# A change to a kernel

A Trainium2 kernel in raw Bass. Each change is traced through the code before it is run; then its result is given, and at the end why.

## The inputs

The reference program's inputs, by name, type and shape:

~~~text
x: float32 [32, 128, 1024]
ctx_4096: float32 [32, 128, 1024]
L0_xattn_Wq: float32 [128, 128]
L0_xattn_bq: float32 [128]
L0_xattn_Wk: float32 [128, 128]
L0_xattn_bk: float32 [128]
L0_xattn_Wv: float32 [128, 128]
L0_xattn_bv: float32 [128]
L0_xattn_Wo: float32 [128, 128]
L0_xattn_bo: float32 [128]
L0_xattn_gn_w: float32 [128]
L0_xattn_gn_b: float32 [128]
L1_xattn_Wq: float32 [1024, 1024]
L1_xattn_Aq: float32 [1024, 16]
L1_xattn_Bq: float32 [16, 1024]
L1_xattn_Wk: float32 [1024, 256]
L1_xattn_Ak: float32 [1024, 16]
L1_xattn_Bk: float32 [16, 256]
L1_xattn_Wv: float32 [1024, 256]
L1_xattn_Av: float32 [1024, 16]
L1_xattn_Bv: float32 [16, 256]
L1_xattn_Wo: float32 [1024, 1024]
L1_xattn_Ao: float32 [1024, 16]
L1_xattn_Bo: float32 [16, 1024]
~~~

## The kernel

This version passes the check below. Parts that the changes do not touch are left out, as marked.

~~~python
from contextlib import ExitStack
import concourse.bass as bass
from concourse import mybir
F32 = mybir.dt.float32
F32R = mybir.dt.float32r
BF16 = mybir.dt.bfloat16
ALU = mybir.AluOpType
ACT = mybir.ActivationFunctionType
AX_X = mybir.AxisListType.X
P = 128
BANK = 512
DMA = 16
def xattn_two_layers(nc, x, ctx_4096, Wq0, bq0, Wk0, bk0, Wv0, bv0, Wo0, bo0, gn_w, gn_b,
                     Wq, Aq, Bq, Wk, Ak, Bk, Wv, Av, Bv, Wo, Ao, Bo, out):
    B, E, L = x.shape
    HID = Wq.shape[1]
    KV = Wk.shape[1]
    R = Aq.shape[1]
    NC = HID // P
# ... lines 20 to 24 left out
    GQ = P // HD
    NQ = NKV // GQ
# ... lines 27 to 29 left out
    GB = 4
    NG = B // GB
    PAIRS = B // 2
    PRODUCTS = 7
    LORA_SCALE = 32.0 / 16.0
    SCORE0 = float(E) ** -0.5
# ... lines 36 to 39 left out
    with ExitStack() as ctx:
# ... lines 41 to 51 left out
        def scratch(name, shape, dt=F32):
            return nc.dram_tensor(name, shape, dt, kind="Internal").ap()
# ... lines 54 to 65 left out
        y_in, yT, x_in = [None, None], [None, None], [None, None]
        y_in[0] = sb("y_in0", [P, L])
        yT[0] = sb("yT0", [P, NC, 2, P], F32R)
        x_in[0] = sb("x_in0", [P, L])
        y_in[1] = sb("y_in1", [P, L])
        x_in[1] = sb("x_in1", [P, L])
        yT[1] = sb("yT1", [P, NC, 2, P], F32R)
        x_hi = sb("x_hi", [P, L], F32R)
# ... lines 74 to 79 left out
        lora_aT = {m: sb(f"lora_aT_{m}", [P, HID], F32R) for m in ("kv", "o")}
        lora_b = {m: sb(f"lora_b_{m}", [P, lora_cols[m]], F32R) for m in ("kv", "o")}
        lora_a, lora_a3, lora_b3 = {}, {}, {}
# ... lines 83 to 91 left out
        bqk = sb("bqk", [P, 2, P])
        score_bias = sb("score_bias", [P, P])
        columns = sb("columns", [P, 5])
        bq_col, bv_col, bo_col, gnw_col, gnb_col = (columns[:, i:i + 1] for i in range(5))
        bq_scaled = sb("bq_scaled", [P, 1])
# ... lines 97 to 99 left out
        gram = sb("gram", [P, P])
        t1 = sb("t1", [P, P])
        s_bq = sb("s_bq", [P, P])
        att = sb("att", [P, P])
        n1 = sb("n1", [P, P])
        mix = sb("mix", [P, P])
# ... lines 106 to 109 left out
        xbias, mv, st, dev, nm, st2, ve, rstd, gsc, gbi = (
# ... lines 111 to 174 left out
        def f32(ap):
            return ap.bitcast(F32)
        wqT0, wkT0, woT0 = (w0T[:, i, :] for i in range(3))
        S = {n: ctx.enter_context(nc.semaphore(n)) for n in (
# ... lines 179 to 183 left out
            "yT_mm", "yT_hi", "yT_lo", "ysum", "gram_mm", "gram_m", "gram_h", "gram_turn", "gram", "t1_mm", "t1", "sbq",
            "s_mm", "s_sb", "s_max", "s_neg", "s_exp", "s_rec", "att", "n1_mm", "n1", "mix_mm",
            "mix", "mix_hi", "mix_lo", "xbias", "x_hi", "x_lo", "mx_mm", "bn", "agg", "st",
            "st1_mm", "dev", "nm", "st2", "st2_mm", "ve", "pow", "gsc", "gbi", "h", "kv_mm",
            "kv", "kv_keys", "kT_mm", "kT_hi", "kT", "h_out0", "h_out1", "kv_out0", "kv_out1", "stack_ones",
# ... lines 189 to 195 left out
        CONST = {n: i + 1 for i, n in enumerate((
            "zero_kv", "ident_zero", "mask_zero", "ident", "above", "mask", "ones", "avg", "zero_q", "zero_o"))}
        units = [("kv", c, 0) for c in range(NC)]
        units += [("q", c, half) for c in range(NC) for half in range(2)]
        units += [("o", *of) for c in range(GROUP) for of in ((c, 0), (c, 1), (c + GROUP, 1), (c + GROUP, 0))]
        N_UNITS = len(units)
        FIRST_Q, FIRST_O = NC, NC + 2 * NC
        def units_of(b):
            if b == 0:
                return ()
            if b < 3:
                return (FIRST_Q + b - 1,)
            return (FIRST_Q + 2, FIRST_Q + 3) if b == 3 else (FIRST_Q + b,)
        def raw_of(n):
            return (n - FIRST_Q) % 2
        def raw_in(n):
            if n < FIRST_O:
                return DMA * ((n - FIRST_Q) // 2 + 1)
            return DMA * NC + DMA * GQ * ((n - FIRST_O) // 2 + 1)
        def raw_piece(n):
            return wkv_raw[:, units[n][1], :] if n < FIRST_Q else w_raw[raw_of(n)][:]
        def prep_parts(n):
            m, c, half = units[n]
            raw = raw_piece(n)
            if m == "kv":
                return raw, wkv_hi[:, c, :], wkv_lo[:, c, :]
            hi, lo = (wq[:, half * GROUP:(half + 1) * GROUP, part, c, :].rearrange(
                "p j (g d) -> p g j d", g=GQ) for part in range(2))
            return raw.rearrange("p (g j d) -> p g j d", g=GQ, j=GROUP), hi, lo
        def raw_out(n):
            return DMA * ((n - FIRST_O) // 2 + 1)
# ... lines 227 to 246 stand in the diff
        small_freed = {key: small_uses[i - 2][1:] for i, (key, _, _) in enumerate(small_uses) if i >= 2}
        QUERY_SLOTS = 4 * NC * NG
        STEP = 16
        END = QUERY_SLOTS + STEP * PAIRS
        PRODUCT_SLOTS = {i: (m, part) for m, both in enumerate(((0, 1), (2, 3), (4, 5), (7, 8), (9, 10), (11, 12), (13, 15)))
# ... lines 252 to 260 left out
        for w in range(FIRST_SCORES, END):
# ... lines 262 to 264 left out
            if chunk < len(LOG_GROUPS) and n >= GB * NQ * GROUP * (LOG_GROUPS[chunk][-1] + 1):
# ... lines 266 to 268 left out
                elif i == 0:
                    log_slot[chunk] = w + 7
                    log_steps.add(pair)
            if n == SCORE_UNITS or w < rest:
                continue
# ... lines 274 to 306 left out
        def score_half(n):
            group, of = divmod(n // GQ, GB * NQ)
# ... lines 309 to 323 left out
        READS = 11
# ... lines 325 to 384 left out
        def tensor_program(pe):
# ... lines 386 to 390 left out
            def turn_y(b):
                if b >= B:
                    return
                pe.wait_ge(S[f"y_in{b % 2}"], DMA * (b // 2 + 1))
                if b:
                    pe.wait_ge(S["yT_lo"], 2 * b)
                else:
                    pe.wait_ge(S["const"], CONST["ident"])
                for c in range(NC):
                    m = pe.transpose(banks[0][:, c * P:(c + 1) * P], y_in[b % 2][:, c * P:(c + 1) * P], ident[:])
                    if c % 4 == 3:
                        m.then_inc(S["yT_mm"], 1)
            def stack_lora(m):
                pe.wait_ge(S[f"lora_stack_{m}"], 3)
                for half in range(2):
                    ps = small_bank("lora", m, half)
                    for c in range(4):
                        t = pe.transpose(ps[:, c * P:(c + 1) * P], lora_a3[m][:, 4 * half + c, :], ident[:])
                    t.then_inc(S["lora_turn"], 1)
            def prep_product(n):
                m, c, half = units[n]
                ps = small_bank("prep", n)
                pe.wait_ge(S[f"lora_stack_{m}"], 5)
                pe.wait_ge(S["lora_aT"], LORA_AT[m] + 2)
                pe.matmul(ps, lora_aT[m][:, c * P:(c + 1) * P], lora_b[m][:, half * BANK:(half + 1) * BANK],
                          start=True, stop=True).then_inc(S["prep_mm"], 1)
            def turn_layer0():
                pe.wait_ge(S["w0_in"], 11 * DMA)
                pe.wait_ge(S["const"], CONST["ones"])
                for i in range(3):
                    m = pe.transpose(bank(4)[:, i * P:(i + 1) * P], w0_raw[:, i, :], ident[:])
                m.then_inc(S["w0_turn"], 1)
                for i in range(2):
                    m = pe.matmul(bank(5)[:, i * P:(i + 1) * P], ones_row[:], bias_rows[:, i, :], start=True, stop=True)
                m.then_inc(S["bias_spread"], 1)
            def gram_products(b):
                if b:
                    pe.wait_ge(S["gram_m"], b)
                    pe.wait_ge(S["gram_h"], b)
                for c in range(NC):
                    if c % 4 == 0:
                        pe.wait_ge(S["yT_lo"], 2 * b + c // 4 + 1)
# ... lines 433 to 443 stand in the diff
                        pe.wait_ge(S["yT_lo"], c // 4 + 1)
                        pe.wait_ge(S["wkv_lo_dve" if c % 2 else "wkv_lo_pool"], c // 2 + 1)
                    for part, w in ((0, wkv_hi), (0, wkv_lo), (1, wkv_hi)):
                        first = c == 0 and part == 0 and w is wkv_hi
                        m = pe.matmul(bank(2), yT[b % 2][:, c, part, :], w[:, c, :], start=first,
# ... lines 449 to 451 left out
            def turn_gram(b):
                ps = small_bank("gram", b)
                pe.wait_ge(S["gram_m"], b + 1)
                pe.transpose(ps[:, 0:P], gram_mixed[:], ident[:]).then_inc(S["gram_turn"], 1)
            def mean_product(b):
                ps = small_bank("st1", b)
                pe.wait_ge(S["const"], CONST["avg"])
                pe.wait_ge(S["st"], b + 1)
                pe.matmul(ps[:, 0:1], ones_avg[:], st, start=True, stop=True).then_inc(S["st1_mm"], 1)
            def var_product(b):
                ps = small_bank("st2", b)
                pe.wait_ge(S["st2"], b + 1)
                pe.matmul(ps[:, 0:1], ones_avg[:], st2, start=True, stop=True).then_inc(S["st2_mm"], 1)
            def t1_product(b):
                ps = small_bank("t1", b)
                pe.wait_ge(S["w0T"], 1)
                pe.wait_ge(S["gram"], b + 1)
                pe.matmul(ps[:, 0:P], gram[:], wkT0, start=True, stop=True).then_inc(S["t1_mm"], 1)
            def score_product(b):
                ps = small_bank("s", b)
                pe.wait_ge(S["t1"], b + 1)
                pe.matmul(ps[:, 0:P], wqT0, t1[:], start=True, stop=False)
                pe.wait_ge(S["sbq"], b + 1)
                pe.matmul(ps[:, 0:P], s_bq[:], wkT0, start=False, stop=True).then_inc(S["s_mm"], 1)
            def n1_product(b):
                ps = small_bank("n1", b)
                pe.wait_ge(S["att"], b + 1)
                pe.matmul(ps[:, 0:P], att[:], woT0, start=True, stop=True).then_inc(S["n1_mm"], 1)
            def mix_product(b):
                ps = small_bank("mix", b)
                pe.wait_ge(S["n1"], b + 1)
                pe.matmul(ps[:, 0:P], wv0[:], n1[:], start=True, stop=True)
                pe.matmul(ps[:, P:P + 1], n1[:], bv_col, start=True, stop=True).then_inc(S["mix_mm"], 1)
            def turn_k(b):
                ps = small_bank("kT", b)
                pe.wait_ge(S["kv_keys"], b + 1)
                for c in range(KV // P):
                    m = pe.transpose(ps[:, c * P:(c + 1) * P], kv_sb[b % 2][:, c * P:(c + 1) * P], ident[:])
                m.then_inc(S["kT_mm"], 1)
            def mixed_x(b):
                pe.wait_ge(S["bqk"], 1)
                pe.wait_ge(S["x_lo"], b + 1)
                if b:
                    pe.wait_ge(S["h"], b)
                pe.wait_ge(S["mix_lo"], b + 1)
                for part, xs in ((0, x_hi), (0, x_lo), (1, x_hi)):
                    for half in range(2):
                        m = pe.matmul(bank(4 + half), mix_split[:, part, :], xs[:, half * BANK:(half + 1) * BANK],
                                      start=part == 0 and xs is x_hi, stop=part == 1)
                m.then_inc(S["mx_mm"], 1)
            def turn_h(i):
# ... lines 503 to 508 left out
                else:
                    pe.wait_ge(S["kv"], B)
# ... lines 511 to 542 left out
            def project_o(pair, m, part):
                done = READS * pair
                if part == 0:
# ... lines 546 to 548 left out
                    if m == 0:
                        if pair:
                            pe.wait_ge(S["o"], done - 4)
                        else:
                            pe.wait_ge(S["hT_lo"], 2 * B)
                    elif m == 1:
                        if pair:
                            pe.wait_ge(S["o"], done - 1)
                        else:
                            pe.wait_ge(S["q_lo"], NC * NG - 1)
                    elif m == 2:
                        if pair:
                            pe.wait_ge(S["o"], done)
                        else:
                            pe.wait_ge(S["q_lo"], NC * NG)
                    elif m == 3:
                        pe.wait_ge(S["o"], done + 2)
                    elif m < 6:
                        pe.wait_ge(S["o"], done + 3)
                    else:
                        pe.wait_ge(S["o"], done + 6)
# ... lines 570 to 575 left out
            def scores(n):
                k, g = divmod(n, GQ)
                place = score_place[n]
                if n == 0:
                    pe.wait_ge(S["h"], B)
                    pe.wait_ge(S["kT"], B)
                    pe.wait_ge(S["ve"], B)
# ... lines 583 to 630 left out
                m.then_inc(S["pv_mm"], 1)
            turn_y(0)
            stack_lora("kv")
            prep_product(0)
            for n in range(NC):
                if n + 1 < NC:
# ... lines 637 to 659 stand in the diff
                if last:
                    turn_h(0)
                kv_products(b, (5,))
                n1_product(b)
                if last:
                    turn_h(1)
                kv_products(b, (6,))
                mix_product(b)
# ... lines 668 to 677 stand in the diff
                    turn_h(3)
                mixed_x(b)
            turn_k(B - 1)
            for w in range(END):
                if w in score_at:
                    scores(score_at[w])
# ... lines 684 to 695 left out
                if w == 0:
                    mean_product(B - 1)
                if w == 1:
                    var_product(B - 1)
# ... lines 700 to 706 left out
        def scalar_program(act):
            def stack_lora(m):
                for half in range(2):
                    act.wait_ge(S["lora_turn"], LORA_AT[m] + half + 1)
                    act.copy(lora_aT[m][:, half * BANK:(half + 1) * BANK], small["lora", m, half]).then_inc(S["lora_hi"], 1)
            def round_yT(b, half):
                if b >= B:
                    return
                if b >= 2 and half == 0:
                    act.wait_ge(S["kv_mm"], b - 1)
                    act.wait_ge(S["gram_mm"], b - 1)
                act.wait_ge(S["yT_mm"], 2 * b + half + 1)
                act.copy(yT_half(b, half, 0), bank(half).rearrange("p (c n) -> p c n", c=4)).then_inc(S["yT_hi"], 1)
            def prep_round(n):
                raw, hi, lo = prep_parts(n)
                if n == FIRST_Q:
                    act.wait_ge(S["lora_stack_q"], 5)
                    act.wait_ge(S["lora_aT"], LORA_AT["q"] + 2)
                    act.wait_ge(S["wkv_lo_pool"], NC // 2)
                    act.wait_ge(S["wkv_lo_dve"], NC // 2)
                act.wait_ge(S["prep_merged"], n + 1)
# ... lines 728 to 735 left out
            def begin_gram(b):
                if b:
                    act.wait_ge(S["gram_turn"], b)
                    act.wait_ge(S["gram_h"], b)
                act.wait_ge(S["gram_mm"], b + 1)
                act.copy(gram_mixed[:], bank(3)[:, P:2 * P]).then_inc(S["gram_m"], 1)
            def turn_layer0():
                act.wait_ge(S["w0_turn"], 1)
                act.copy(w0T[:].rearrange("p a b -> p (a b)"), bank(4)[:, 0:3 * P]).then_inc(S["w0T"], 1)
                act.wait_ge(S["bias_spread"], 1)
                act.copy(bqk[:].rearrange("p a b -> p (a b)"), bank(5)[:, 0:2 * P]).then_inc(S["bqk"], 1)
            def split_x(b):
                act.wait_ge(S[f"x_in{b % 2}"], DMA * (b // 2 + 1))
                if b:
                    act.wait_ge(S["mx_mm"], b)
                act.copy(x_hi[:], x_in[b % 2][:]).then_inc(S["x_hi"], 1)
            def sum_y(b):
                if b >= B:
                    return
                if b >= 2:
                    act.wait_ge(S["t1"], b - 1)
                act.wait_ge(S[f"y_in{b % 2}"], DMA * (b // 2 + 1))
                act.activation(lora_aT["kv"][:], y_in[b % 2][:], ACT.Copy,
                               accum_out=y_sum[:, b % 2:b % 2 + 1]).then_inc(S["ysum"], 1)
                if b:
                    act.wait_ge(S["s_mm"], b)
                act.wait_ge(S["ysum"], b + 1)
                act.activation(s_bq[:], bqk[:, 0, :], ACT.Copy, scale=y_sum[:, b % 2:b % 2 + 1]).then_inc(S["sbq"], 1)
            def round_mix(b):
                act.wait_ge(S["mix"], b + 1)
                act.copy(mix_split[:, 0, :], mix[:]).then_inc(S["mix_hi"], 1)
            def softmax0(b):
                act.wait_ge(S["s_neg"], b + 1)
                act.activation(att[:], att[:], ACT.Exp, bias=att_stat[:, 1:2], scale=1.0,
                               accum_out=att_stat[:, 2:3]).then_inc(S["s_exp"], 1)
            def evacuate_n1(b):
                if b:
                    act.wait_ge(S["mix_mm"], b)
                act.wait_ge(S["n1_mm"], b + 1)
                act.copy(n1[:], small["n1", b][:, 0:P]).then_inc(S["n1"], 1)
            def write_h(b):
                if b >= 2:
                    act.wait_ge(S[f"h_out{b % 2}"], DMA * (b // 2))
                act.wait_ge(S["gbi"], b + 1)
                act.activation(h_out[b % 2][:], banks[2][:], ACT.Identity, bias=gbi, scale=gsc).then_inc(S["h"], 1)
            def evacuate_kv(b):
                if b >= 2:
                    act.wait_ge(S[f"kv_out{b % 2}"], 2 * DMA * (b // 2))
                act.wait_ge(S["kv_mm"], b + 1)
                act.copy(kv_sb[b % 2][:, 0:KV].rearrange("p (q d g) -> p q d g", q=NQ, d=HD),
                         bank(2)[:, 0:KV].rearrange("p (q g d) -> p q d g", q=NQ, g=GQ)).then_inc(S["kv_keys"], 1)
                act.copy(kv_sb[b % 2][:, KV:2 * KV], bank(2)[:, KV:2 * KV]).then_inc(S["kv"], 1)
            def evacuate_kT(b):
                if b >= 2:
                    act.wait_ge(S[f"kv_out{b % 2}"], 2 * DMA * (b // 2))
                act.wait_ge(S["kT_mm"], b + 1)
                act.copy(kT_sb[b % 2][:, :, 0, :], small["kT", b][:, 0:KV].rearrange("p (q t) -> p q t", q=NQ)).then_inc(S["kT_hi"], 1)
            def round_hT(i):
                for name in ("gram_mm", "kv_mm", "ysum", "x_hi", "x_lo"):
# ... lines 795 to 835 left out
                act.copy(c_sb[:, 2, :], out_bank(pair, 0)).then_inc(S["kept"], 1)
            stack_lora("kv")
            for half in range(2):
                round_yT(0, half)
            prep_round(0)
# ... lines 841 to 865 stand in the diff
                    round_hT(1)
                round_mix(b)
# ... lines 868 to 878 stand in the diff
                    round_hT(3)
            evacuate_kT(B - 1)
            for w in range(END + 1):
                for n in again_at.get(w - 1, ()):
                    probabilities(n)
# ... lines 884 to 890 left out
                if w == 3:
                    write_h(B - 1)
# ... lines 893 to 898 left out
        def vector_program(dve):
            def stack_lora(m):
                for half in range(2):
                    ps = small["lora", m, half]
                    dst = lora_aT[m][:, half * BANK:(half + 1) * BANK]
                    dve.wait_ge(S["lora_hi"], LORA_AT[m] + half + 1)
                    dve.tensor_tensor(dst[32:64, :], ps[32:64, :], f32(dst[32:64, :]), ALU.subtract).then_inc(S["lora_aT"], 1)
            def rest_yT(b, half):
                if b >= B:
                    return
                dve.wait_ge(S["yT_hi"], 2 * b + half + 1)
                dve.tensor_tensor(yT_half(b, half, 1), bank(half).rearrange("p (c n) -> p c n", c=4),
                                  f32(yT_half(b, half, 0)), ALU.subtract).then_inc(S["yT_lo"], 1)
            def prep_merge(n):
# ... lines 913 to 919 left out
                dve.scalar_tensor_tensor(raw, small["prep", n], LORA_SCALE, raw, ALU.mult, ALU.add).then_inc(S["prep_merged"], 1)
            def begin_gram(b):
                if b:
                    dve.wait_ge(S["t1_mm"], b)
                dve.wait_ge(S["gram_m"], b + 1)
                dve.tensor_tensor(gram[:], bank(3)[:, 0:P], gram_mixed[:], ALU.add).then_inc(S["gram_h"], 1)
            def finish_gram(b):
                dve.wait_ge(S["gram_h"], b + 1)
                dve.wait_ge(S["gram_turn"], b + 1)
                dve.tensor_tensor(gram[:], small["gram", b][:, 0:P], gram[:], ALU.add).then_inc(S["gram"], 1)
            def evacuate_t1(b):
                dve.wait_ge(S["ysum"], b + 1)
                dve.wait_ge(S["t1_mm"], b + 1)
                dve.scalar_tensor_tensor(t1[:], bqk[:, 1, :], y_sum[:, b % 2:b % 2 + 1], small["t1", b][:, 0:P],
                                         ALU.mult, ALU.add).then_inc(S["t1"], 1)
            def partition_stats(b):
                dve.wait_ge(S["xbias"], b + 1)
                dve.wait_ge(S["mx_mm"], b + 1)
                for half in range(2):
                    dve.bn_stats(bn[:, half, :], bank(4 + half)).then_inc(S["bn"], 1)
                dve.wait_ge(S["bn"], 2 * (b + 1))
                dve.bn_aggr(mv, bn[:].rearrange("p a b -> p (a b)")).then_inc(S["agg"], 1)
                dve.wait_ge(S["agg"], b + 1)
                dve.tensor_scalar(st, mv[:, 0:1], xbias, None, ALU.add).then_inc(S["st"], 1)
            def deviation(b):
                mean = small["st1", b][:, 0:1]
                dve.wait_ge(S["st1_mm"], b + 1)
                dve.tensor_tensor(dev, st, mean, ALU.subtract).then_inc(S["dev"], 1)
                dve.tensor_tensor(nm, xbias, mean, ALU.subtract).then_inc(S["nm"], 1)
                dve.wait_ge(S["dev"], b + 1)
                dve.tensor_scalar(st2, dev, dev, mv[:, 1:2], ALU.mult, ALU.add).then_inc(S["st2"], 1)
            def norm_factors(b):
                if b:
                    dve.wait_ge(S["h"], b)
                dve.wait_ge(S["st2_mm"], b + 1)
                dve.tensor_scalar(ve, small["st2", b][:, 0:1], EPS, None, ALU.add).then_inc(S["ve"], 1)
            def norm_scale(b):
                dve.wait_ge(S["pow"], b + 1)
                dve.tensor_scalar(gsc, rstd, gnw_col, None, ALU.mult).then_inc(S["gsc"], 1)
                dve.wait_ge(S["nm"], b + 1)
                dve.wait_ge(S["gsc"], b + 1)
                dve.tensor_scalar(gbi, nm, gsc, gnb_col, ALU.mult, ALU.add).then_inc(S["gbi"], 1)
            def softmax0_begin(b):
                if b:
                    dve.wait_ge(S["n1_mm"], b)
                else:
                    dve.wait_ge(S["score_bias"], 1)
                dve.wait_ge(S["s_mm"], b + 1)
                dve.scalar_tensor_tensor(att[:], small["s", b][:, 0:P], SCORE0, score_bias[:],
                                         ALU.mult, ALU.add).then_inc(S["s_sb"], 1)
# ... lines 970 to 973 left out
            def softmax0_end(b):
                dve.wait_ge(S["s_exp"], b + 1)
                dve.reciprocal(att_stat[:, 3:4], att_stat[:, 2:3]).then_inc(S["s_rec"], 1)
                dve.wait_ge(S["s_rec"], b + 1)
                dve.tensor_scalar(att[:], att[:], att_stat[:, 3:4], None, ALU.mult).then_inc(S["att"], 1)
            def split_mix(b):
                ps = small["mix", b]
                dve.wait_ge(S["mix_mm"], b + 1)
                dve.tensor_tensor(mix[:], ps[:, 0:P], ident[:], ALU.add).then_inc(S["mix"], 1)
                dve.tensor_tensor(xbias, ps[:, P:P + 1], bo_col, ALU.add).then_inc(S["xbias"], 1)
                dve.wait_ge(S["mix_hi"], b + 1)
                dve.tensor_tensor(mix_split[:, 1, :], mix[:], f32(mix_split[:, 0, :]), ALU.subtract).then_inc(S["mix_lo"], 1)
# ... lines 986 to 997 left out
            def rest_kT(b):
                dve.wait_ge(S["kT_hi"], b + 1)
                dve.tensor_tensor(kT_sb[b % 2][:, :, 1, :], small["kT", b][:, 0:KV].rearrange("p (q t) -> p q t", q=NQ),
                                  f32(kT_sb[b % 2][:, :, 0, :]), ALU.subtract).then_inc(S["kT"], 1)
            def split_q(u):
                pair, of = divmod(u, 2)
# ... lines 1004 to 1048 left out
            def out_lo(m, half):
                of = slice(2 * half, 2 * half + 2)
# ... lines 1051 to 1055 left out
            def split_op(pair, m):
# ... lines 1057 to 1070 left out
                dve.tensor_scalar(op_part(m, 0), tile, 1.0, None, ALU.mult).then_inc(S["op_hi"], 1)
                dve.wait_ge(S["op_hi"], PRODUCTS * pair + m + 1)
                dve.tensor_tensor(op_part(m, 1), tile, f32(op_part(m, 0)), ALU.subtract).then_inc(S["op_lo"], 1)
            def combine(pair, which):
                a11, a12, a21, a22 = (c_sb[:, i, :] for i in range(4))
                if which == 1:
                    dve.wait_ge(S["c"], 4 * pair + 4)
                    dve.wait_ge(S["op_lo"], PRODUCTS * pair + 1)
                    dve.tensor_tensor(a11, a11, a21, ALU.subtract).then_inc(S["comb"], 1)
                elif which == 2:
# ... lines 1081 to 1085 left out
                    dve.tensor_tensor(s2_sb[:], a22, a11, ALU.subtract).then_inc(S["comb"], 1)
                elif which == 3:
                    dve.wait_ge(S["comb"], 4 * pair + 2)
                    dve.tensor_tensor(a21, a21, a22, ALU.add).then_inc(S["comb"], 1)
                else:
                    dve.wait_ge(S["op_lo"], PRODUCTS * pair + 2)
                    dve.wait_ge(S["comb"], 4 * pair + 3)
                    dve.tensor_tensor(a12, a12, s2_sb[:], ALU.subtract).then_inc(S["comb"], 1)
            def add_out(pair, which):
                def to(block, *terms):
                    dve.tensor_tensor(block[:], *terms, ALU.add).then_inc(S["o"], 1)
                done, products = READS * pair, PRODUCTS * pair
# ... lines 1098 to 1103 left out
                elif which == 2:
                    dve.wait_ge(S["o"], done + 1)
# ... lines 1106 to 1110 left out
                elif which == 4:
                    dve.wait_ge(S["h_blk1"], DMA * (pair + 1))
                    dve.wait_ge(S["o"], done + 3)
# ... lines 1114 to 1117 left out
                elif which == 6:
                    dve.wait_ge(S["o"], done + 4)
                    to(h_blk[1], m3, h_blk[1][:])
                elif which == 7:
                    dve.wait_ge(S["o"], done + 4)
                    to(s2_sb, m4, s2_sb[:])
                elif which == 8:
                    dve.wait_ge(S["o"], done + 7)
                    to(h_blk[2], s2_sb[:], h_blk[2][:])
                elif which == 9:
                    dve.wait_ge(S["h_blk3"], DMA * (pair + 1))
                    dve.wait_ge(S["o"], done + 7)
                    to(h_blk[3], s2_sb[:], h_blk[3][:])
                elif which == 10:
                    dve.wait_ge(S["o"], done + 6)
                    to(h_blk[1], m5, h_blk[1][:])
                else:
                    dve.wait_ge(S["o"], done + 9)
                    to(h_blk[3], m6, h_blk[3][:])
            dve.wait_ge(S["const"], CONST["zero_kv"])
            dve.wait_ge(S["lora_in_kv"], LORA_IN["kv"])
            for q in range(3):
                dve.tensor_scalar(lora_a3["kv"][:, :, 32 * q:32 * q + 2 * R], lora_a["kv"][:, :, 0:2 * R], 1.0, None,
                                  ALU.mult).then_inc(S["lora_stack_kv"], 1)
            dve.tensor_scalar(lora_b["kv"][:], lora_b3["kv"][:], 1.0, None, ALU.mult).then_inc(S["lora_stack_kv"], 1)
            dve.wait_ge(S["lora_stack_kv"], 4)
            dve.tensor_tensor(lora_b["kv"][64:96, :], lora_b3["kv"][64:96, :], f32(lora_b["kv"][64:96, :]),
                              ALU.subtract).then_inc(S["lora_stack_kv"], 1)
            stack_lora("kv")
            for half in range(2):
                rest_yT(0, half)
            prep_merge(0)
            for n in range(NC):
                if n + 1 < NC:
                    prep_merge(n + 1)
                if n == 1:
                    begin_gram(0)
                if n % 2:
# ... lines 1156 to 1181 stand in the diff
                last = b == B - 1
                if last:
                    split_hT(0)
                if last:
                    split_hT(1)
# ... lines 1187 to 1196 stand in the diff
                    split_hT(3)
            rest_kT(B - 1)
            partition_stats(B - 1)
            for w in range(END + 1):
                if w in score_at:
                    maxima(score_at[w])
                if w - 1 in turn_at:
                    split_hT(turn_at[w - 1])
                if w == 1:
                    deviation(B - 1)
                if w == 2:
                    norm_factors(B - 1)
                if w == 3:
                    norm_scale(B - 1)
# ... lines 1211 to 1249 left out
        def gpsimd_program(pool):
            pool.memset(lora_b3["kv"][:], 0.0)
            pool.memset(lora_a3["kv"][:], 0.0).then_inc(S["const"], 1)
            pool.memset(ident[:], 0.0).then_inc(S["const"], 1)
            pool.memset(score_bias[:], 0.0).then_inc(S["const"], 1)
            pool.wait_ge(S["const"], CONST["ident_zero"])
            pool.affine_select(out=ident[:], in_=ident[:], compare_op=ALU.not_equal, fill=1.0, base=0,
                               pattern=[[-1, P]], channel_multiplier=1).then_inc(S["const"], 1)
            mask = score_bias[:].rearrange("p (b e) -> p b e", b=H0)
            pool.wait_ge(S["const"], CONST["mask_zero"])
            pool.affine_select(out=mask, in_=mask, compare_op=ALU.is_ge, fill=OFF_BLOCK, base=0,
                               pattern=[[-D0, H0], [0, D0]], channel_multiplier=1).then_inc(S["const"], 1)
            pool.wait_ge(S["const"], CONST["above"])
            pool.affine_select(out=mask, in_=mask, compare_op=ALU.is_ge, fill=OFF_BLOCK, base=D0 - 1,
                               pattern=[[D0, H0], [0, D0]], channel_multiplier=-1).then_inc(S["const"], 1)
            pool.memset(ones_row[:], 1.0).then_inc(S["const"], 1)
            pool.memset(minus_half[:], -0.5)
            pool.memset(ones_avg[:], 1.0 / P).then_inc(S["const"], 1)
            for m in ("q", "o"):
                pool.memset(lora_b3[m][:], 0.0)
                pool.memset(lora_a3[m][:], 0.0).then_inc(S["const"], 1)
            def prep_rest(n):
                raw, hi, lo = prep_parts(n)
                pool.wait_ge(S["prep_hi"], n + 1)
                pool.tensor_tensor(lo, raw, f32(hi), ALU.subtract).then_inc(S["wkv_lo_pool" if n < FIRST_Q else "prep_lo"], 1)
            def out_sum(made, a, b):
                for c in range(GROUP):
                    done = pool.tensor_tensor(made[:, c, :], a[:, c, :], b[:, c, :], ALU.subtract)
                done.then_inc(S["wo_mix"], 1)
# ... lines 1279 to 1294 left out
            def power(b):
                pool.wait_ge(S["ve"], b + 1)
                pool.tensor_tensor(rstd, ve, minus_half[:], ALU.pow).then_inc(S["pow"], 1)
            def stack_lora(m):
                stack = S[f"lora_stack_{m}"]
                pool.wait_ge(S["const"], CONST[f"zero_{m}"])
                pool.wait_ge(S[f"lora_in_{m}"], LORA_IN[m])
# ... lines 1302 to 1311 stand in the diff
            for b in range(B):
                pool.wait_ge(S["x_hi"], b + 1)
                pool.tensor_tensor(x_lo[:], x_in[b % 2][:], f32(x_hi[:]), ALU.subtract).then_inc(S["x_lo"], 1)
                if b and units_of(b - 1) and units_of(b - 1)[-1] < FIRST_O:
# ... lines 1316 to 1323 stand in the diff
            pool.wait_ge(S["prep_mm"], N_UNITS)
            pool.wait_ge(S["h"], B)
            pool.memset(k_stack[LSE_ROWS, :, :, :].bitcast(F32), -1.0).then_inc(S["stack_ones"], 1)
            pool.wait_ge(S["stack_ones"], 1)
            out_weights()
        def sync_program(sp):
# ... lines 1330 to 1340 left out
            def load_lora_b(m):
                sp.wait_ge(S["const"], CONST[f"zero_{m}"])
                for a, first, b, col in factors[m]:
                    for q in range(3):
                        sp.dma_start(lora_b3[m][32 * q + first:32 * q + first + R, col:col + b.shape[1]],
                                     b).then_inc(S[f"lora_in_{m}"], DMA)
            def load_y(b):
# ... lines 1348 to 1352 left out
                sp.dma_start(y_in[b % 2][:], ctx_4096[b]).then_inc(S[f"y_in{b % 2}"], DMA)
            def load_x(b):
                if b >= B:
                    return
                if b >= 2:
                    sp.wait_ge(S["x_hi"], b - 1)
                    sp.wait_ge(S["x_lo"], b - 1)
                sp.dma_start(x_in[b % 2][:], x[b]).then_inc(S[f"x_in{b % 2}"], DMA)
            def load_raw(n):
# ... lines 1362 to 1364 left out
                of = slice(half * BANK, (half + 1) * BANK)
# ... lines 1366 to 1370 left out
                if m == "q":
                    sp.dma_start(w_raw[i][:], Wq[c * P:(c + 1) * P, of]).then_inc(S[f"w_raw{i}"], DMA)
                else:
                    rows = Wo.rearrange("(q g j d) n -> q j g d n", q=NQ, g=GQ, j=GROUP)[c // GROUP, c % GROUP]
                    for g in range(GQ):
                        sp.dma_start(w_raw[i][g * HD:(g + 1) * HD, :], rows[g, :, of]).then_inc(S[f"w_raw{i}"], DMA)
            def finish_unit(n):
                m, c, half = units[n]
                if m == "o":
                    sp.wait_ge(S["prep_merged"], n + 1)
                    sp.dma_start(wo_dram[(n - FIRST_O) % 4, :, c % GROUP, :], w_raw[raw_of(n)][:]).then_inc(
# ... lines 1382 to 1385 left out
            def write_h(b):
                sp.wait_ge(S["h"], b + 1)
                sp.dma_start(h_dram[b], h_out[b % 2][:]).then_inc(S[f"h_out{b % 2}"], DMA)
            def write_kv(b):
                sp.wait_ge(S["kv"], b + 1)
                sp.wait_ge(S["kT"], b + 1)
# ... lines 1392 to 1399 left out
            def put_q(pair):
                group, of = divmod(pair, NC // 2)
# ... lines 1402 to 1425 left out
            def load_queries(n):
# ... lines 1427 to 1435 left out
                stack = f32(q_stack[score_place[n] // GQ][:, g, :, :]).rearrange("r j n -> r (j n)")
                rows = q_dram[k, g * HD:(g + 1) * HD]
                done = S[f"score_in{score_place[n]}"]
                sp.dma_start(stack[BOTH_ROWS], rows.rearrange("d a n -> (d a) n")).then_inc(done, DMA)
                sp.dma_start(stack[THIRD_ROWS], rows[:, 0, :]).then_inc(done, DMA)
            def load_again(n):
# ... lines 1442 to 1448 left out
                stack = f32(again_stack(k)[:, g:g + 2, :, :]).rearrange("r g j n -> r g (j n)")
                rows = q_dram[k, g * HD:(g + 2) * HD].rearrange("(g d) a n -> g d a n", g=2)
                done = S[f"again_in{n // 2 % 4}"]
                sp.dma_start(stack[BOTH_ROWS], rows.rearrange("g d a n -> (d a) g n")).then_inc(done, DMA)
                sp.dma_start(stack[THIRD_ROWS], rows[:, :, 0, :].rearrange("g d n -> d g n")).then_inc(done, DMA)
            def load_rows(k):
                group, of = divmod(k, GB * NQ)
# ... lines 1456 to 1482 left out
            def load_block(pair, i):
                if pair >= PAIRS:
                    return
                b, of = block_of(pair, i)
# ... lines 1487 to 1491 left out
            def write_block(pair, i):
                b, of = block_of(pair, i)
# ... lines 1494 to 1498 left out
            for i in range(2):
                chunks = slice(i * NC // 2, (i + 1) * NC // 2)
# ... lines 1501 to 1612 left out
def kernel(**inputs):
# ... lines 1614 to 1618 left out
    for name in _INS:
        a = np.ascontiguousarray(inputs[name])
        arrays[f"in_{name}"] = a
        args.append(nc.dram_tensor(f"in_{name}", a.shape, mybir.dt.from_np(a.dtype), kind="ExternalInput").ap())
# ... lines 1623 to 1627 left out
~~~

## The check

Each version is built for the chip and then run in the instruction-level simulator with its race detector on. The run must end, and the outputs must be finite and agree with the reference within bounds. A version can fail by a data race, a semaphore race, a deadlock, NaN or inf, wrong values, a read of memory that it has not written, or a refusal by the build. The simulator fills memory that was never written with NaN and refuses most reads of bytes that still belong to an earlier tile.

## Change 1, to the kernel above

~~~diff
--- before.py
+++ after.py
@@ -227,20 +227,23 @@
         factors = {"kv": ((Ak, 0, Bk, 0), (Av, R, Bv, KV)), "q": ((Aq, 0, Bq, 0),), "o": ((Ao, 0, Bo, 0),)}
         LORA_IN = {"kv": 8 * DMA, "q": 4 * DMA, "o": 11 * DMA}
         LORA_AT = {"kv": 0, "q": 2, "o": 4}
+        STACKED = {1: "q", 6: "o"}
+        FIRST_CHAIN = {3: ("gram", "gram"), 4: ("t1", "t1"), 5: ("s", "s_sb"), 7: ("n1", "n1")}
         small_uses = [(("lora", m, h), "lora_aT", LORA_AT[m] + h + 1) for m in ("kv",) for h in range(2)]
-        small_uses += [(("prep", n), "prep_merged", n + 1) for n in range(NC)]
+        for n in range(NC):
+            small_uses.append((("prep", n), "prep_merged", n + 1))
+            if n in FIRST_CHAIN:
+                key, freed = FIRST_CHAIN[n]
+                small_uses.append(((key, 0), freed, 1))
+        small_uses.append((("mix", 0), "xbias", 1))
         for b in range(B):
-            small_uses.append((("gram", b), "gram", b + 1))
             if b:
-                small_uses.append((("st1", b - 1), "nm", b))
-            small_uses.append((("t1", b), "t1", b + 1))
-            if b:
-                small_uses.append((("st2", b - 1), "ve", b))
-            small_uses += [(("s", b), "s_sb", b + 1), (("n1", b), "n1", b + 1), (("mix", b), "xbias", b + 1)]
-            if b:
-                small_uses.append((("kT", b - 1), "kT", b))
-            if b < 2:
-                small_uses += [(("lora", "qo"[b], h), "lora_aT", LORA_AT["qo"[b]] + h + 1) for h in range(2)]
+                small_uses += [(("gram", b), "gram", b + 1), (("st1", b - 1), "nm", b), (("t1", b), "t1", b + 1),
+                               (("st2", b - 1), "ve", b), (("s", b), "s_sb", b + 1), (("n1", b), "n1", b + 1),
+                               (("mix", b), "xbias", b + 1), (("kT", b - 1), "kT", b)]
+            if b in STACKED:
+                m = STACKED[b]
+                small_uses += [(("lora", m, h), "lora_aT", LORA_AT[m] + h + 1) for h in range(2)]
             small_uses += [(("prep", n), "prep_merged", n + 1) for n in units_of(b)]
         small_uses += [(("kT", B - 1), "kT", B), (("st1", B - 1), "nm", B), (("st2", B - 1), "ve", B)]
         small = {key: bank(6 + i % 2) for i, (key, _, _) in enumerate(small_uses)}
@@ -433,11 +436,8 @@
                     m = pe.matmul(bank(3)[:, 0:2 * P], yT[b % 2][:, c, 0, :], yT[b % 2][:, c, :, :],
                                   start=c == 0, stop=c == NC - 1)
                 m.then_inc(S["gram_mm"], 1)
-            EARLY = NC - 3
-            def kv_products(b, chunks, early=False):
+            def kv_products(b, chunks):
                 for c in chunks:
-                    if b == 0 and early != (c < EARLY):
-                        continue
                     if c == 0 and b:
                         pe.wait_ge(S["kv"], b)
                     if b == 0:
@@ -637,23 +637,32 @@
                     prep_product(n + 1)
                 if n == 0:
                     gram_products(0)
+                if n == 2:
+                    turn_gram(0)
+                    turn_layer0()
+                if n == 3:
+                    t1_product(0)
                 if n == 4:
-                    turn_layer0()
+                    score_product(0)
+                    turn_y(1)
                 if n >= 3:
-                    kv_products(0, (n - 3,), early=True)
-            for b in range(B):
-                if b:
-                    gram_products(b)
+                    kv_products(0, (n - 3,))
+                if n == 6:
+                    n1_product(0)
+            kv_products(0, (5, 6))
+            mix_product(0)
+            kv_products(0, (7,))
+            mixed_x(0)
+            for b in range(1, B):
+                gram_products(b)
                 last = b == B - 1
                 kv_products(b, (0,))
                 turn_gram(b)
                 kv_products(b, (1,))
-                if b:
-                    mean_product(b - 1)
+                mean_product(b - 1)
                 t1_product(b)
                 kv_products(b, (2,))
-                if b:
-                    var_product(b - 1)
+                var_product(b - 1)
                 score_product(b)
                 turn_y(b + 1)
                 kv_products(b, (3, 4))
@@ -668,10 +677,9 @@
                 if last:
                     turn_h(2)
                 kv_products(b, (7,))
-                if b:
-                    turn_k(b - 1)
-                if b < 2:
-                    stack_lora("qo"[b])
+                turn_k(b - 1)
+                if b in STACKED:
+                    stack_lora(STACKED[b])
                 for n in units_of(b):
                     prep_product(n)
                 if last:
@@ -841,25 +849,33 @@
             for n in range(NC):
                 if n == 1:
                     begin_gram(0)
-                if n == 4:
+                if n == 2:
                     turn_layer0()
+                    act.wait_ge(S["bqk"], 1)
+                    sum_y(0)
+                if n == 5:
+                    round_yT(1, 0)
+                    softmax0(0)
+                if n == 6:
+                    round_yT(1, 1)
                 if n + 1 < NC:
                     prep_round(n + 1)
-            act.wait_ge(S["bqk"], 1)
-            sum_y(0)
-            for b in range(B):
+            split_x(0)
+            evacuate_n1(0)
+            round_mix(0)
+            evacuate_kv(0)
+            sum_y(1)
+            for b in range(1, B):
                 last = b == B - 1
                 split_x(b)
-                if b:
-                    begin_gram(b)
-                if b and units_of(b - 1) and units_of(b - 1)[-1] < FIRST_O:
+                begin_gram(b)
+                if units_of(b - 1) and units_of(b - 1)[-1] < FIRST_O:
                     prep_round(units_of(b - 1)[-1])
                 round_yT(b + 1, 0)
                 softmax0(b)
                 if last:
                     round_hT(0)
-                if b:
-                    write_h(b - 1)
+                write_h(b - 1)
                 round_yT(b + 1, 1)
                 evacuate_n1(b)
                 if last:
@@ -868,11 +884,10 @@
                 if last:
                     round_hT(2)
                 evacuate_kv(b)
-                if b:
-                    evacuate_kT(b - 1)
+                evacuate_kT(b - 1)
                 sum_y(b + 1)
-                if b < 2:
-                    stack_lora("qo"[b])
+                if b in STACKED:
+                    stack_lora(STACKED[b])
                 for n in units_of(b)[:-1]:
                     prep_round(n)
                 if last:
@@ -1156,26 +1171,34 @@
                     raw, hi, lo = prep_parts(n)
                     dve.wait_ge(S["prep_hi"], n + 1)
                     dve.tensor_tensor(lo, raw, f32(hi), ALU.subtract).then_inc(S["wkv_lo_dve"], 1)
-            dve.wait_ge(S["bqk"], 1)
-            dve.wait_ge(S["const"], CONST["mask"])
-            dve.wait_ge(S["w0_in"], 11 * DMA)
-            dve.tensor_scalar(bq_scaled[:], bq_col, SCORE0 * L, None, ALU.mult).then_inc(S["bq_scaled"], 1)
-            dve.wait_ge(S["bq_scaled"], 1)
-            dve.scalar_tensor_tensor(score_bias[:], bqk[:, 1, :], bq_scaled[:], score_bias[:],
-                                     ALU.mult, ALU.add).then_inc(S["score_bias"], 1)
-            for b in range(B):
-                if b:
-                    partition_stats(b - 1)
-                    begin_gram(b)
+                if n == 2:
+                    finish_gram(0)
+                if n == 3:
+                    dve.wait_ge(S["bqk"], 1)
+                    dve.wait_ge(S["const"], CONST["mask"])
+                    dve.wait_ge(S["w0_in"], 11 * DMA)
+                    dve.tensor_scalar(bq_scaled[:], bq_col, SCORE0 * L, None, ALU.mult).then_inc(S["bq_scaled"], 1)
+                    dve.wait_ge(S["bq_scaled"], 1)
+                    dve.scalar_tensor_tensor(score_bias[:], bqk[:, 1, :], bq_scaled[:], score_bias[:],
+                                             ALU.mult, ALU.add).then_inc(S["score_bias"], 1)
+                    evacuate_t1(0)
+                if n == 4:
+                    softmax0_begin(0)
+                if n == 5:
+                    rest_yT(1, 0)
+                    softmax0_end(0)
+                if n == 6:
+                    rest_yT(1, 1)
+            split_mix(0)
+            for b in range(1, B):
+                partition_stats(b - 1)
+                begin_gram(b)
                 finish_gram(b)
-                if b:
-                    deviation(b - 1)
+                deviation(b - 1)
                 evacuate_t1(b)
-                if b:
-                    norm_factors(b - 1)
+                norm_factors(b - 1)
                 softmax0_begin(b)
-                if b:
-                    norm_scale(b - 1)
+                norm_scale(b - 1)
                 rest_yT(b + 1, 0)
                 softmax0_end(b)
                 rest_yT(b + 1, 1)
@@ -1187,10 +1210,9 @@
                 split_mix(b)
                 if last:
                     split_hT(2)
-                if b:
-                    rest_kT(b - 1)
-                if b < 2:
-                    stack_lora("qo"[b])
+                rest_kT(b - 1)
+                if b in STACKED:
+                    stack_lora(STACKED[b])
                 for n in units_of(b):
                     prep_merge(n)
                 if last:
@@ -1302,10 +1324,16 @@
                 for q in range(3):
                     pool.tensor_scalar(lora_a3[m][:, :, 32 * q:32 * q + R], lora_a[m][:, :, 0:R], 1.0, None,
                                        ALU.mult).then_inc(stack, 1)
-                pool.tensor_scalar(lora_b[m][:], lora_b3[m][:], 1.0, None, ALU.mult).then_inc(stack, 1)
+                for half in range(2):
+                    of = slice(half * BANK, (half + 1) * BANK)
+                    done = pool.tensor_scalar(lora_b[m][:, of], lora_b3[m][:, of], 1.0, None, ALU.mult)
+                done.then_inc(stack, 1)
                 pool.wait_ge(stack, 4)
-                pool.tensor_tensor(lora_b[m][64:96, :], lora_b3[m][64:96, :], f32(lora_b[m][64:96, :]),
-                                   ALU.subtract).then_inc(stack, 1)
+                for half in range(2):
+                    of = slice(half * BANK, (half + 1) * BANK)
+                    done = pool.tensor_tensor(lora_b[m][64:96, of], lora_b3[m][64:96, of], f32(lora_b[m][64:96, of]),
+                                              ALU.subtract)
+                done.then_inc(stack, 1)
                 pool.wait_ge(stack, 5)
             for n in range(0, NC, 2):
                 prep_rest(n)
@@ -1316,8 +1344,8 @@
                     prep_rest(units_of(b - 1)[-1])
                 if b:
                     power(b - 1)
-                if b < 2:
-                    stack_lora("qo"[b])
+                if b + 1 in STACKED:
+                    stack_lora(STACKED[b + 1])
                 for n in units_of(b)[:-1]:
                     prep_rest(n)
             power(B - 1)
~~~

### Trace

1. Hunks in order.
- Slot table: `small_uses` interleaves gram, t1, s and n1 of batch 0 among the "kv" prep units (banks 6/7). The q stack moves to b=1 and the o stack to b=6.
- `kv_products`: the `early` filter is dropped (bank 2).
- PE: the batch-0 chain moves into the n loop, and `for b` now starts at 1.
- ACT: `turn_layer0`, the `bqk` wait and `sum_y(0)` move to n == 2. `round_yT(1, ·)` and `softmax0(0)` move to n == 5 and 6.
- DVE: `finish_gram(0)`, `score_bias`, `evacuate_t1(0)`, the softmax and `rest_yT(1, ·)` move into the loop.
- DVE, Pool: stack placement changes; Pool `tensor_scalar`/`tensor_tensor` on `lora_b` are split into halves.

2. Slot table against PE order. The table gives lora kv 0/1, prep0, 1, 2, 3, gram0, prep4, t1, prep5, s, prep6, prep7, n1, mix. PE issues `prep_product(n + 1)` first in each trip. Trip 2 is prep3, gram; trip 3 is prep4, t1; trip 4 is prep5, s; trip 5 is prep6; trip 6 is prep7, n1; then mix. The orders agree. At b=1 the table has gram, st1, t1, st2, s, n1, mix, kT, lora q, prep8, as the PE loop has. `small_freed` uses the entry two back, e.g. prep7 waits for s through `s_sb` 1, which DVE raises in trip 4.

3. kv products: trips 3 to 7 issue c = 0 to 4, then 5, 6 and 7. Each c appears once; c=0 starts and the group stays alone in bank 2. c=0 needs `wkv_lo_pool` 1; c=1 needs `wkv_lo_dve` 1, which DVE raises in its trip n=1. The removed filter leaves no chunk twice.

4. Does the moved chain deadlock?
- PE trip 2: `turn_gram(0)` needs `gram_m` 1 (ACT trip 1) and prep2 merged (DVE trip 1).
- ACT trip 2 waits `w0_turn` and `bias_spread`, both from PE trip 2. It then runs `sum_y(0)` and `prep_round(3)`, whose `prep_merged` 4 comes from DVE at the start of trip 2.
- DVE trip 3 waits `prep_hi` 4, `bqk` and `t1_mm` 1. PE t1 needs `w0T` and `gram`, both ahead.
- PE trip 4: `score_product(0)` needs `t1` 1 and `sbq` 1, both reachable.
- ACT trip 5 `softmax0(0)` needs `s_neg`, from DVE trip 4. PE trip 6 needs `att`, from DVE trip 5.
- `mix_product(0)` needs `n1`, from ACT after its loop, which `prep_round(7)` precedes. DVE trip 6 supplies merge 7.

No cycle appears in the printed lines.

5. What does the moved `sum_y(0)` write? `act.activation(lora_aT["kv"][:], y_in[b % 2][:], ACT.Copy, accum_out=...)` uses all 1024 columns of `lora_aT["kv"]` as its discarded output. The question is whether that buffer is dead at ACT trip 2. `prep_product(n)` reads `lora_aT[m][:, c * P:(c + 1) * P]`, and units 0 to 7 have m == "kv", c = n. So c = 4, 5, 6, 7 read columns 512:1024 in PE trips 3 to 6.

6. Can a wait hold `sum_y(0)` back? Before the write its own waits are only `y_in0` ≥ 16; the b≥2 wait is skipped. Ahead of it on ACT are `w0_turn`, `bias_spread` 1 and `bqk` 1. `bias_spread` is raised by PE in trip 2, after `prep_product(3)`. TensorE matmuls complete in program order, so products 0 to 3 are done. `prep_product(4)` is issued after that increment, and nothing ACT waited for covers it.

7. Can a wait hold `prep_product(4)` until the write is over? Its waits are the slot (two back is prep3, `prep_merged` 4), `lora_stack_kv` 5 and `lora_aT` 2. `prep_merged` 4 comes from DVE trip 2, which waits on nothing after `sum_y(0)`. So the matmul read of columns 512:640 and the ACT write of the same bytes are unordered both ways. `prep_product(5)` is likewise ahead of `score_product(0)` on PE; its slot wait is prep4 merged (`prep_merged` 5, DVE trip 3), and its merge precedes DVE's `ysum` wait. It is unordered too.

8. Products 6 and 7 follow `score_product(0)`, which waits `t1` 1. `evacuate_t1(0)` waits `ysum` 1, so these two read the buffer after it was filled with y. The low-rank update for kv chunks 6 and 7 is then computed from y rows instead of the stacked A factors: finite wrong weights on every schedule.

9. Before the change `sum_y(0)` stood after the ACT loop, behind `prep_round(7)` with `prep_merged` 8. That implies `prep_mm` 8, the last read. The moved call lost exactly that cover. The lines after `lora_b` that fill other dictionaries are left out, but the "kv" key is printed with one buffer, and both writer and reader name it.

10. Remaining places.
- `s_bq`, `y_sum` and `t1` in batch 0 are written before their reads by `sbq`, `ysum` and `t1` waits.
- `turn_y(1)` overwrites banks 0 and 1 after `yT_lo` 2, so batch 0 has been evacuated.
- Bank 4 and 5 readers in `turn_layer0` finish before `mixed_x(0)`, which waits `bqk` 1; the earlier `w0T` copy is on the same ACT queue, and PE itself waited `w0T` in `t1_product(0)`.
- The Pool halves carry the increment on the second instruction. Completion is not a barrier between Q7 cores, but each core's share of both halves is its own partitions, and the instruction completes when all eight cores are done; each core runs its shares in turn. The stack count remains 5.
- The q stack is prepared by Pool at b=0 and turned by PE at b=1, before unit 8. The o stack is prepared at Pool b=5, ahead of its first unit 24.

11. Weighing. Two consequences share one cause. The unordered ACT write against the PE reads of products 4 and 5 exists on any schedule as a missing edge, and comes earlier than the wrong kv weights of chunks 6 and 7 show in an output. The race detector is expected to report `lora_aT["kv"]` first; wrong values would follow if it did not.

Verdict before the run: it fails with a data race (chance of passing: 3 in 100).

### Result

The version failed with a data race.

~~~text
RaceCondition: Single-core race (core 0)
WRITE(lora_aT_kv_69) without proper synchronization with prior op READ(lora_aT_kv_69) which is PE instruction #35, but this WRITE is only synchronized with PE instructions through #34.
Prior Instruction I-220 :  PE Matmult wait:S[lora_aT]>=2 out=[dt.float32@bank3_set+512:[[1024, 128], [1, 512]]] in=[dt.float32r@lora_b_kv_71_set:[[512, 128], [1, 512]], dt.float32r@lora_aT_kv_69_set+512:[[1024, 128], [1, 128]]] start_tensor_calc=True stop_tensor_calc=True tile_size=(128, 128) tile_position=(0, 0)  update:S[prep_mm]++1
Current Instruction I-9686 : ACT Activation wait:S[y_in0]>=16 out=[dt.float32r@lora_aT_kv_69_set:[[1024, 128], [1, 1024]], dt.float32@y_sum_83_set:[[2, 128], [1, 1]]] in=[dt.float32@y_in0_53_set:[[1024, 128], [1, 1024]], 0, 1, 0] func=ActivationFunctionType.Copy  update:S[ysum]++1
~~~

## Trying a fix

Steps 5 to 7 found it: I-9686 is the `sum_y(0)` activation filling `lora_aT_kv_69`; I-220, PE #35, is product 4, reading from column 512. A wait for `prep_mm` 8 would deadlock through `score_product(0)`. Batch 0 needs another discard buffer: `x_hi`, unused until `split_x(0)`.

~~~diff
--- before.py
+++ after.py
@@ -764,5 +764,6 @@
                     act.wait_ge(S["t1"], b - 1)
                 act.wait_ge(S[f"y_in{b % 2}"], DMA * (b // 2 + 1))
-                act.activation(lora_aT["kv"][:], y_in[b % 2][:], ACT.Copy,
+                discard = lora_aT["kv"] if b else x_hi
+                act.activation(discard[:], y_in[b % 2][:], ACT.Copy,
                                accum_out=y_sum[:, b % 2:b % 2 + 1]).then_inc(S["ysum"], 1)
                 if b:
~~~

`split_x(0)` overwrites `x_hi` behind ACT's own wait for `ysum` 1, and Pool and PE read it only after that. `sum_y(1)` returns to `lora_aT["kv"]` behind `prep_round(7)`. Products 4 to 7 keep their factors. The space total is unchanged. The main risk is a hidden second fault: the sync engine's load order, or staging buffers that the later "o" stack must find intact, both in left-out lines. Chance of passing: 80 in 100.

The patched version passed the check.

The run confirms that batch 0's discarded output can go to `x_hi`, which cures the fault on the checked schedule; the patched version was not run on a chip. No wait is added, and nothing of the change is given up. The forecast's doubts about left-out lines, the load order and the "o" staging, brought no failure. That `x_hi` is free at that point was judged from the printed lines alone; that no left-out line uses or aliases it earlier rests on the passing run.

## Why change 1 failed

An overwrite needs a semaphore path from the earlier reads and writes of the same bytes on other engines; here the last reads are the ones left uncovered. The rule comes from the message; the Trainium skill's overview says that engines run in parallel and synchronize only through semaphores. In the passing kernel, `sum_y(0)` stood behind `prep_round(7)` and its wait for `prep_merged` 8, likely reached only after all eight products.

A chip would be harmed (not run): step 8's wrong factors for chunks 6 and 7 need no unlucky timing.

The trace in hindsight. The forecast before the first run was right, and steps 5 to 7 decided it. Recounted from 0, prep4 is entry 7 of the slot table, two after prep3, so it waits for `prep_merged` 4; prep7 is entry 12, two after s.

In step 7, "its merge precedes DVE's `ysum` wait" holds for the merge of unit 4, which product 5's slot waits for. The merge of unit 5 itself stands in DVE trip 4, after that wait in trip 3. The conclusion is unchanged.

Steps 7 and 9 lean on left-out lines of `prep_merge`: step 9 for its wait on `prep_mm`, step 7 for the absence of a wait on anything after `sum_y(0)`. Step 8's wrong values were not reached by the failing run. The patched version does not have them, since `sum_y(1)`, the next writer of `lora_aT["kv"]`, follows `evacuate_kv(0)`, whose `kv_mm` wait places it after all eight products.

To carry over. When a call moves earlier, check every buffer it writes, including a discarded full-size output beside `accum_out`, and find the semaphore path from that buffer's last readers and writers on other engines to the new place. Where a reader itself waits for the moved call, as products 6 and 7 do here, an added wait would deadlock, and the call needs another buffer or another place.
